# Start-up of the attention loop: issue of the first group's row DMAs across queues, timing of its maximum, lead length, and order of cuts against sums

A Trainium2 kernel in raw Bass, reviewed for correctness before it was run.

## The reference

~~~python
import numpy as np
import jax
import jax.numpy as jnp
def _softmax(x, axis=-1):
    return jax.nn.softmax(x, axis=axis)
def _gelu(x):
    return jax.nn.gelu(x, approximate=True)
def _silu(x):
    return jax.nn.silu(x)
def _sigmoid(x):
    return jax.nn.sigmoid(x)
def _layernorm(x, axis=-1, eps=1e-05):
    m = jnp.mean(x, axis=axis, keepdims=True)
    v = jnp.var(x, axis=axis, keepdims=True)
    return (x - m) / jnp.sqrt(v + eps)
def _scatter_add(tgt, idx, src, axis=0):
    return tgt.at[idx].add(src)
def _segment_sum(src, seg, n):
    return jax.ops.segment_sum(src, seg, n)
kernel_name = 'mk_macaron_d1_jaxref_r8_e3f896'
def setup_inputs(seed: int=0):
    np.random.seed(seed)
    _w = jnp.asarray
    def _L0_attn_setup():
        import jax, jax.numpy as jnp
        import numpy as np
        B, S, HID = (2, 256, 128)
        NH = 16
        HD = HID // NH
        BASE = 10000.0
        def rotate_half(x):
            x1, x2 = jnp.split(x, 2, axis=-1)
            return jnp.concatenate((-x2, x1), axis=-1)
        key = jax.random.key(seed)
        ks = jax.random.split(key, 9)
        sc = 1.0 / np.sqrt(HID)
        inp = {'x': jax.random.normal(ks[0], (B, S, HID), dtype=jnp.float32), 'wq': jax.random.normal(ks[1], (HID, HID), dtype=jnp.float32) * sc, 'bq': jnp.zeros((HID,), dtype=jnp.float32), 'wk': jax.random.normal(ks[2], (HID, HID), dtype=jnp.float32) * sc, 'bk': jnp.zeros((HID,), dtype=jnp.float32), 'wv': jax.random.normal(ks[3], (HID, HID), dtype=jnp.float32) * sc, 'bv': jnp.zeros((HID,), dtype=jnp.float32), 'wo': jax.random.normal(ks[4], (HID, HID), dtype=jnp.float32) * sc, 'bo': jnp.zeros((HID,), dtype=jnp.float32)}
        return inp
    _L0_attn_in = _L0_attn_setup()
    def _L0_ffn_setup():
        import jax, jax.numpy as jnp
        import numpy as np
        EPS = 1e-06
        LN_EPS = 1e-05
        def _absmean_core(W):
            gamma = jnp.mean(jnp.abs(W)) + EPS
            Ws = W / gamma
            Wq = jnp.sign(Ws) * jnp.minimum(jnp.round(jnp.abs(Ws)), 1.0)
            return (Wq, gamma)
        @jax.custom_vjp
        def absmean(W):
            return _absmean_core(W)[0]
        def _absmean_fwd(W):
            Wq, gamma = _absmean_core(W)
            return (Wq, gamma)
        def _absmean_bwd(gamma, g):
            return (g / gamma,)
        absmean.defvjp(_absmean_fwd, _absmean_bwd)
        def layernorm(x, w, b, eps=LN_EPS):
            mu = jnp.mean(x, axis=-1, keepdims=True)
            var = jnp.mean((x - mu) ** 2, axis=-1, keepdims=True)
            return (x - mu) * jax.lax.rsqrt(var + eps) * w + b
        key = jax.random.key(seed)
        k1, k2, k3 = jax.random.split(key, 3)
        d, h = (128, 512)
        B, T = (8, 256)
        return {'x': jax.random.normal(k1, (B, T, d), jnp.float32), 'W_fc': jax.random.normal(k2, (h, d), jnp.float32), 'ln_w': jnp.ones((h,), jnp.float32), 'ln_b': jnp.zeros((h,), jnp.float32), 'W_proj': jax.random.normal(k3, (d, h), jnp.float32)}
    _L0_ffn_in = _L0_ffn_setup()
    _d = {'L0_attn_x': _L0_attn_in['x'], 'L0_attn_wq': _L0_attn_in['wq'], 'L0_attn_bq': _L0_attn_in['bq'], 'L0_attn_wk': _L0_attn_in['wk'], 'L0_attn_bk': _L0_attn_in['bk'], 'L0_attn_wv': _L0_attn_in['wv'], 'L0_attn_bv': _L0_attn_in['bv'], 'L0_attn_wo': _L0_attn_in['wo'], 'L0_attn_bo': _L0_attn_in['bo'], 'L0_ffn_W_fc': _L0_ffn_in['W_fc'], 'L0_ffn_ln_w': _L0_ffn_in['ln_w'], 'L0_ffn_ln_b': _L0_ffn_in['ln_b'], 'L0_ffn_W_proj': _L0_ffn_in['W_proj']}
    _x0 = _d['L0_attn_x']
    _d['L0_attn_x'] = jax.random.normal(jax.random.fold_in(jax.random.key(seed), 1), (1, 2048, 128), dtype=_x0.dtype)
    del _x0
    return _d
def reference(L0_attn_x, L0_attn_wq, L0_attn_bq, L0_attn_wk, L0_attn_bk, L0_attn_wv, L0_attn_bv, L0_attn_wo, L0_attn_bo, L0_ffn_W_fc, L0_ffn_ln_w, L0_ffn_ln_b, L0_ffn_W_proj):
    def _L0_attn_ref(x, wq, bq, wk, bk, wv, bv, wo, bo):
        import jax, jax.numpy as jnp
        import numpy as np
        B, S, HID = (2, 256, 128)
        NH = 16
        HD = HID // NH
        BASE = 10000.0
        def rotate_half(x):
            x1, x2 = jnp.split(x, 2, axis=-1)
            return jnp.concatenate((-x2, x1), axis=-1)
        b, s, _ = x.shape
        def proj(w, bias):
            return (x @ w.T + bias).reshape(b, s, NH, HD).transpose(0, 2, 1, 3)
        q = proj(wq, bq)
        k = proj(wk, bk)
        v = proj(wv, bv)
        inv_freq = 1.0 / BASE ** (jnp.arange(0, HD, 2, dtype=jnp.float32) / HD)
        t = jnp.arange(s, dtype=jnp.float32)
        freqs = jnp.einsum('i,j->ij', t, inv_freq)
        emb = jnp.concatenate((freqs, freqs), axis=-1)
        cos = jnp.cos(emb)[None, None]
        sin = jnp.sin(emb)[None, None]
        q = q * cos + rotate_half(q) * sin
        k = k * cos + rotate_half(k) * sin
        scores = jnp.einsum('bhqd,bhkd->bhqk', q, k) / np.sqrt(HD).astype(np.float32)
        attn = jax.nn.softmax(scores, axis=-1)
        out = jnp.einsum('bhqk,bhkd->bhqd', attn, v)
        out = out.transpose(0, 2, 1, 3).reshape(b, s, HID)
        return out @ wo.T + bo
    def _L0_ffn_ref(x, W_fc, ln_w, ln_b, W_proj):
        import jax, jax.numpy as jnp
        import numpy as np
        EPS = 1e-06
        LN_EPS = 1e-05
        def _absmean_core(W):
            gamma = jnp.mean(jnp.abs(W)) + EPS
            Ws = W / gamma
            Wq = jnp.sign(Ws) * jnp.minimum(jnp.round(jnp.abs(Ws)), 1.0)
            return (Wq, gamma)
        @jax.custom_vjp
        def absmean(W):
            return _absmean_core(W)[0]
        def _absmean_fwd(W):
            Wq, gamma = _absmean_core(W)
            return (Wq, gamma)
        def _absmean_bwd(gamma, g):
            return (g / gamma,)
        absmean.defvjp(_absmean_fwd, _absmean_bwd)
        def layernorm(x, w, b, eps=LN_EPS):
            mu = jnp.mean(x, axis=-1, keepdims=True)
            var = jnp.mean((x - mu) ** 2, axis=-1, keepdims=True)
            return (x - mu) * jax.lax.rsqrt(var + eps) * w + b
        h = jnp.einsum('btd,hd->bth', x, absmean(W_fc))
        h = jax.nn.gelu(h, approximate=False)
        h = layernorm(h, ln_w, ln_b)
        return jnp.einsum('bth,dh->btd', h, absmean(W_proj))
    x = L0_attn_x
    x = x + 0.5 * _L0_ffn_ref(_layernorm(x, axis=-1), L0_ffn_W_fc, L0_ffn_ln_w, L0_ffn_ln_b, L0_ffn_W_proj)
    x = x + _L0_attn_ref(_layernorm(x, axis=-1), L0_attn_wq, L0_attn_bq, L0_attn_wk, L0_attn_bk, L0_attn_wv, L0_attn_bv, L0_attn_wo, L0_attn_bo)
    x = x + 0.5 * _L0_ffn_ref(_layernorm(x, axis=-1), L0_ffn_W_fc, L0_ffn_ln_w, L0_ffn_ln_b, L0_ffn_W_proj)
    return x
_drawn_inputs = setup_inputs
def setup_inputs(seed=0):
    import zlib
    import numpy as np
    out = dict(_drawn_inputs(seed))
    spreads = {'L0_attn_bq': (0.0, 0.8),
     'L0_attn_bk': (0.0, 0.8),
     'L0_attn_bv': (0.0, 0.8),
     'L0_attn_bo': (0.0, 0.8),
     'L0_ffn_ln_w': (1.0, 0.2),
     'L0_ffn_ln_b': (0.0, 0.1)}
    factors = {'L0_attn_wq': 8.0, 'L0_attn_wk': 8.0, 'L0_attn_wv': 3.562, 'L0_attn_wo': 3.195}
    for name, (base, spread) in spreads.items():
        noise = np.random.default_rng([zlib.crc32(name.encode()), seed]).standard_normal(out[name].shape)
        drawn = base * np.exp(spread * noise) if base else spread * noise
        out[name] = jnp.asarray(drawn.astype(out[name].dtype))
    for name, factor in factors.items():
        out[name] = (out[name] * factor).astype(out[name].dtype)
    return out
~~~

## The kernel before

This version passed the check below.

Parts that the change does not touch are left out, as marked.

~~~python
from contextlib import ExitStack
import numpy as np
import concourse.bass as bass
from concourse import mybir
F32 = mybir.dt.float32
BF16 = mybir.dt.bfloat16
ALU = mybir.AluOpType
ACT = mybir.ActivationFunctionType
AX = mybir.AxisListType
P = 128
S = 2048
D = 128
H = 512
NH = 16
HD = D // NH
NT = S // P
CT = 4
NC = NT // CT
CS = CT * P
KH = H // P
LN_EPS = 1e-5
ABS_EPS = 1e-6
Q_PART = (0, 1, 0, 1, 2, 0)
K_PART = (0, 1, 1, 0, 0, 2)
HR = 64
R_QK = len(Q_PART) * HD
R_ALL = R_QK + 3
PAIRS = NH // 2
SCALE = float(1.0 / np.sqrt(np.float32(HD)))
VW = 2 * HD
VCOLS = NH * VW + 32 - VW
A_STEP = CT * NC
B_STEP = 2 * NT
QH = CS // 2
PV_LAG = 2
LEAD_FIRST = 31
LEAD = 25
LEAD_STEP = 64
CUTS_FIRST = 11
FILL_FROM = 8
FILL_MORE = 14
PRING = 16
NG = NC * PAIRS
UNITS = NG * A_STEP
TOP_AT = 1
CUT_AT = 3
REC_AT = 6
OUT_AT = 2
ROW_DMAS = 4
OD_DMAS = 4
TURNS = ((0, 0), (1, 0), (0, 1), (1, 1), (0, 2), (0, 3), (1, 2), (1, 3))
ORDER = [(g, q, kb) for g, kb in TURNS for q in range(CT)]
ORDER += [(g, u % CT, u // CT) for g in range(2, NG) for u in range(A_STEP)]
LAST_OF = [max(n for n, (of, _, _) in enumerate(ORDER) if of == g) for g in range(NG)]
WIDE_FROM = (2 * (UNITS - LEAD) + 3) // 4 * 4
WIDE = 5
WIDE_OUT_AT = 6
LATE = {(NG - 2, 19): ("O", 0), (NG - 2, 23): ("O", 1), (NG - 2, 31): ("O", 2),
        (NG - 1, 11): ("F", 0), (NG - 1, 15): ("F", 1), (NG - 1, 23): ("F", 2), (NG - 1, 27): ("H", 0)}
WARM = 7
W_DMAS = 9
QK_SEQ = ("K0", "Q0", "K1", "K2", "K3")
UNIT_SEQ = (("K0", 0), ("K0", 1), ("Q0", 0), ("Q0", 1), ("K1", 0), ("K1", 1), ("K2", 0), ("Q1", 0),
            ("K2", 1), ("Q1", 1), ("K3", 0), ("K3", 1), ("Q2", 0), ("Q2", 1), ("Q3", 0), ("Q3", 1))
UNIT_BANK = (3, 2, 3, 2, 2, 3, 7, 4, 5, 6, 4, 6, 7, 4, 6, 7)
XT_BANK = (2, 3, 2, 3, 2, 3, 6, 7)
V_BANK = (4, 5, 5, 5)
PLACE_SEQ = (("K0", 0), ("Q0", 0), ("K0", 1), ("Q0", 1), ("K1", 0), ("K1", 1), ("K2", 0), ("K2", 1), ("K3", 0), ("K3", 1))
PLACE_BANK = (4, 6, 4, 6, 4, 6, 4, 6, 4, 6)
PARTS = 3
Q_STEPS = 3
Q_DMAS = len(Q_PART)
C_EXP = 3
C_ONE = 1
C_RING = PRING // 2
def rope_tables():
    inv = (1.0 / 10000.0 ** (np.arange(0, HD, 2, dtype=np.float32) / np.float32(HD))).astype(np.float32)
    ang = (np.arange(S, dtype=np.float32)[:, None] * inv[None, :]).astype(np.float32).astype(np.float64)
    cos = np.concatenate([np.cos(ang), np.cos(ang)], 1)
    sin = np.concatenate([-np.sin(ang), np.sin(ang)], 1)
    both = np.stack([cos, sin], 0).astype(np.float32)
    both = np.broadcast_to(both.reshape(2, S, 1, HD), (2, S, NH, HD)).reshape(2, S, P)
    return np.ascontiguousarray(both.transpose(2, 0, 1))
def macaron(nc, x, wq, bq, wk, bk, wv, bv, wo, bo, w_fc, ln_w, ln_b, w_proj, out):
    rope_dram = nc.inline_tensor(rope_tables(), name="rope_tables").ap()
    q_dram = nc.dram_tensor("q_bounce", [NC - 1, P, 3, CS], BF16, kind="Internal").ap()
    k_dram = nc.dram_tensor("part_bounce", [len(QK_SEQ), P // 2, 3, CS], BF16, kind="Internal").ap()
    ones_dram = nc.inline_tensor(np.full((3, PAIRS // 2, S // 2), 0x3F803F80, np.uint32).view(np.float32), name="ones_rows").ap()
    recip_dram = nc.dram_tensor("recip_bounce", [NC - 1, P, CS // HD], F32, kind="Internal").ap()
    with ExitStack() as ctx:
        def sb(name, shape, dt=F32):
            return ctx.enter_context(nc.sbuf_tensor(name, shape, dt))
        def sem(name):
            return ctx.enter_context(nc.semaphore(name))
        ps = ctx.enter_context(nc.psum_tensor("ps", [P, 8, 512], F32))
        psb = ps[:, :, :].bitcast(BF16)
        FC, TP = 0, 7
        PR = (4, 6)
        TB, MB, WB = 4, 5, 6
        A0, EXP, PO = 0, (4, 5, 7), 6
        X = sb("X", [P, NT, D])
        X1 = sb("X1", [P, NT, D])
        X2 = sb("X2", [P, NT, D])
        Y = X1
        XB = sb("XB", [P, NT, D])
        ring = sb("ring", [P, PRING, CS])
        hid = (ring[:, 0:KH, :], ring[:, 3 * KH:4 * KH, :])
        sq = ring[:, KH:2 * KH, :]
        sqsum = ring[:, 2 * KH:2 * KH + 2, :]
        XT = ring[:, 2 * KH + 2:2 * KH + 4, :]
        xn = sb("xn", [P, 2, CT, D])
        st = sb("st", [P, NT, 6])
        mv = sb("mv", [P, NT, 2])
        ve = sb("ve", [P, NT])
# ... lines 115 to 143 left out
        WT = sb("WT", [P, 2, D])
        WQK = sb("WQK", [P, 2, 2, D])
# ... lines 146 to 159 left out
        KT = sb("KT", [P, PAIRS, S], BF16)
        QT = sb("QT", [P, PAIRS, S], BF16)
        XF = QT[:, 0:2, :].rearrange("p j n -> p (j n)").bitcast(F32)
        OT = X[:, :, :].rearrange("p t d -> p (t d)")
        OD = rope[:, :, 0:2 * CS].rearrange("p k (c n) -> p c k n", c=2)
# ... lines 165 to 172 left out
        mp = sb("mp", [P, 2, 32], BF16)
        mrow = sb("mrow", [P, 2, 32], BF16)
        outT = sb("outT", [P, 2, QH])
        dense = sb("dense", [P, 2, CS // HD])
# ... lines 177 to 238 left out
        q_in = [[sem(f"q_in{h}_{c}") for c in range(1, NC)] for h in range(2)]
        m_in = [[sem(f"m_in{h}_{j}") for j in range(PAIRS)] for h in range(2)]
        a_ready = sem("a_ready")
        a_free = sem("a_free")
# ... lines 243 to 248 left out
        mp_ready = sem("mp_ready")
        rows_ready = sem("rows_ready")
        o_out = [[sem(f"o_out{h}_{x}") for x in range(2)] for h in range(2)]
        od_rec = sem("od_rec")
        rec_out = sem("rec_out")
        rec_in = sem("rec_in")
        ot_ready = sem("ot_ready")
        turned = sem("turned")
        taken = sem("taken")
        o_ready = sem("o_ready")
        y_ready = sem("y_ready")
        y_out = sem("y_out")
        y_half = sem("y_half")
        block = ctx.enter_context(nc.Block())
        def row_slots(h, j, c, a):
            to = QT[HR * h + R_QK:HR * h + R_ALL, j, c * CS:(c + 1) * CS]
            return to.rearrange("r (q a n) -> r q a n", q=CT, a=4)[:, :, a, :]
        def sum_rows(h, kind, half, g):
            j, c = g % PAIRS, g // PAIRS
            r, to = 64 * h + 32 * half + HD * kind, 64 * h + HD * j
            if kind and c < NC - 1:
                n = HD // 2
                return (dense[to + n * half:to + n * (half + 1), c % 2, :],
                        outT[r:r + 1, g % 2, :].rearrange("r (x n) -> r x n", x=n))
            return (OD[to:to + HD, c % 2, kind, half * QH:(half + 1) * QH], outT[r:r + HD, g % 2, :])
        def q_slots(h, c, r):
            at = q_dram[c - 1].rearrange("(j h d) s n -> h d j s n", h=2, d=HD)
            return QT[HR * h + HD * r:HR * h + HD * (r + 1), :, c * CS:(c + 1) * CS], at[h][:, :, Q_PART[r], :]
        def half_slots(h, s, r):
            n, c = "QK".index(QK_SEQ[s][0]), int(QK_SEQ[s][1])
            at = k_dram[s].rearrange("(j h d) s n -> h d j s n", h=2, d=HD)
            return ((QT, KT)[n][HR * h + HD * r:HR * h + HD * (r + 1), PAIRS // 2:PAIRS, c * CS:(c + 1) * CS],
                    at[h][:, :, (Q_PART, K_PART)[n][r], :])
        def unit_bank(x, k):
            return UNIT_BANK[UNIT_SEQ.index((x, k))]
        def unit_emptied(x, k):
            before = UNIT_SEQ[:UNIT_SEQ.index((x, k)) + 1]
            if x in QK_SEQ:
                return unit_turned, sum(y in QK_SEQ for y, _ in before)
            return unit_kept, sum(y not in QK_SEQ for y, _ in before)
        def place_emptied(x, par):
            return place_ev, PLACE_SEQ.index((x, par)) + 1
        def place_bank(x, par):
            return PLACE_BANK[PLACE_SEQ.index((x, par))]
        def fc_bank(n, k):
            return FC + ((n * KH + k) % 2 if n < NC else k)
        def hid_of(n):
            return hid[n % 2 if n < NC else 0]
        def late_tiles(bank):
            return ps[:, bank, :].rearrange("p (t d) -> p t d", t=CT)
        def o_tiles(c):
            return late_tiles(A0 + c % 2 if c < NC - 1 else TP)
        def f_tiles(c):
            return late_tiles((A0 + 1, A0, A0 + 1, PR[0])[c])
        def exp_bank(n):
            if n < WIDE_FROM:
                return EXP[n % C_EXP]
            i = (n - WIDE_FROM) % WIDE
            return EXP[(WIDE_FROM + i) % C_EXP] if i < C_EXP else A0 + i - 1
        def chunk(t, c):
            return t[:, bass.ds(c * CT, CT), :]
        @block.sync
        def _(sp):
            tokens = x.rearrange("a (t p) d -> p (a t) d", p=P)
            sp.dma_start(wfc_n[:, :, :], w_fc.rearrange("(k p) d -> p k d", p=P)).then_inc(wf_in, 16)
            sp.dma_start(X[:, 0:CT, :], tokens[:, 0:CT, :]).then_inc(x0_in, 16)
            sp.dma_start(wpj_n[:, :], w_proj).then_inc(wp_in, 16)
            sp.dma_start(X[:, CT:NT, :], tokens[:, CT:NT, :]).then_inc(x_in, 16)
            sp.wait_ge(x_in, 16)
            sp.wait_ge(w_in, 16 * W_DMAS)
            for n in range(2):
                sp.dma_start(rope[:, n, :], rope_dram[:, n, :]).then_inc(rope_in, 16)
            for h in range(2):
                sp.dma_start(KT[HR * h + R_QK:HR * h + R_ALL, PAIRS // 2:PAIRS, :].bitcast(F32), ones_dram).then_inc(k_ones_in, 16)
            def rows(g):
                j, c = g % PAIRS, g // PAIRS
                sp.wait_ge(rows_ready, g + 1)
                for a in range(4):
                    sp.dma_start(row_slots(0, j, c, a), mrow[32 * a:32 * a + 3 * CT, g % 2, :])\
                        .then_inc(m_in[0][j], 16)
            def sums(g):
                sp.wait_ge(po_free, g + C_ONE + 1)
                if g >= 2 * PAIRS and g % PAIRS == 0:
                    sp.wait_ge(ot_ready, g // PAIRS - 1)
                for kind in range(2):
                    for half in range(2):
                        to, at = sum_rows(0, kind, half, g)
                        sp.dma_start(to, at).then_inc(o_out[0][g % 2], 16)
            def spread(c):
                sp.wait_ge(od_rec, c + 1)
                sp.dma_start(recip_dram[c], dense[:, c % 2, :]).then_inc(rec_out, 16)
                sp.wait_ge(rec_out, 16 * (c + 1))
                whole = recip_dram[c].rearrange("(g s) n -> g (s n)", s=HD)
                sp.dma_start(OD[:, c % 2, 1, :], whole.unsqueeze(1).broadcast_to([NH, HD, CS])).then_inc(rec_in, 16)
            def q_bounce(c):
                sp.wait_ge(q_step, 7 * c)
                sp.dma_start(q_dram[c - 1], q_cut[:, :, :]).then_inc(q_out, 16)
            def q_scatter(c, first):
                sp.wait_ge(q_out, 16 * c)
                for r in range(first, first + Q_DMAS // 2):
                    to, at = q_slots(0, c, r)
                    sp.dma_start(to, at).then_inc(q_in[0][c - 1], 16)
            def half_bounce(s):
                sp.wait_ge(cut2, s + 1)
                sp.dma_start(k_dram[s], parts[s % PARTS][P // 2:P, :, :]).then_inc(half_out[s], 16)
            def half_scatter(s):
                sp.wait_ge(half_out[s], 16)
                for r in range(Q_DMAS):
                    to, at = half_slots(0, s, r)
                    sp.dma_start(to, at).then_inc(half_in[0][s], 16)
            half_bounce(0)
            half_bounce(1)
            half_scatter(0)
            half_scatter(1)
            for s in range(2, len(QK_SEQ)):
                half_bounce(s)
                half_scatter(s)
            rows(0)
            for g in range(NG):
                if g < CUTS_FIRST:
                    rows(g + 1)
                if g:
                    sums(g - 1)
                if CUTS_FIRST <= g < NG - 1:
                    rows(g + 1)
                if g > PAIRS and g % PAIRS == 3:
                    spread(g // PAIRS - 1)
                c = g // Q_STEPS
                if 1 <= c < NC:
                    if g % Q_STEPS == 0:
                        q_bounce(c)
                    else:
                        q_scatter(c, Q_DMAS // 2 * (g % Q_STEPS - 1))
            sums(NG - 1)
            y_rows = out.rearrange("a (t p) d -> p (a t) d", p=P)
            for c in range(NC - 1):
                sp.wait_ge(y_ready, c + 1)
                sp.dma_start(y_rows[:, c * CT:(c + 1) * CT, :], chunk(Y, c)).then_inc(y_out, 16)
            sp.wait_ge(y_half, 1)
            sp.dma_start(y_rows[:, NT - CT:NT - CT // 2, :], Y[:, NT - CT:NT - CT // 2, :]).then_inc(y_out, 16)
            sp.wait_ge(y_out, 16 * (NC + 1))
        @block.gpsimd
        def _(pool):
            g = nc.gpsimd
            for free, credit in ((p_ready, C_EXP), (pv_done, C_RING), (po_free, C_ONE)):
                pool.sem_inc(free, credit)
            g.memset(ident[:, :], 0.0)
            g.memset(identb[:, :], 0.0)
            g.memset(place[:, :, :, :, :], 0.0)
            g.memset(mp[:, :, :], 0.0).then_inc(ident0, 1)
            pool.wait_ge(ident0, 1)
            g.affine_select(out=ident[:, :], in_=ident[:, :], compare_op=ALU.not_equal, fill=1.0, base=0,
                            pattern=[[-1, P]], channel_multiplier=1).then_inc(made, 1)
# ... lines 402 to 461 left out
            def q_piece(c, piece):
# ... lines 463 to 469 left out
                elif piece == 1:
# ... lines 471 to 474 left out
                    g.tensor_tensor(a, a, b, ALU.add).then_inc(q_step, 1)
                else:
                    pool.wait_ge(q_step, done + 4)
                    g.tensor_tensor(q_cut[:, 1, :], a, q_cut[:, 0, :], ALU.subtract).then_inc(q_step, 1)
# ... lines 479 to 486 left out
            MSTEPS = 4
            def cut_max(i):
# ... lines 489 to 499 left out
                if i >= 2:
                    pool.wait_ge(rows_ready, i - 1)
                step(g.tensor_tensor(parts[:, :, 0, :], zero, whole, ALU.subtract))
                step(g.tensor_tensor(left, whole, parts[:, :, 0, :], ALU.add))
# ... lines 504 to 507 left out
            def rows(i):
                j, c = i % PAIRS, i // PAIRS
                pool.wait_ge(rows_ready, i + 1)
                for a in range(4):
                    g.dma_start(row_slots(1, j, c, a), mrow[32 * a + 3 * CT:32 * a + 6 * CT, i % 2, :])\
                        .then_inc(m_in[1][j], 16)
            def sums(i):
                pool.wait_ge(po_free, i + C_ONE + 1)
# ... lines 516 to 538 left out
            for i in range(NG):
                if i == NG - 1:
                    for c in range(NC - 1):
                        ln_scale(2, c, c)
                if i < CUTS_FIRST:
                    cut_max(i + 1)
                    rows(i + 1)
                if i:
                    sums(i - 1)
                if CUTS_FIRST <= i < NG - 1:
                    cut_max(i + 1)
                    rows(i + 1)
# ... lines 551 to 569 left out
        def _(dve):
# ... lines 571 to 580 left out
            def norm_rows(which, src, c, b):
# ... lines 582 to 585 left out
                for i in range(CT):
                    last = v.tensor_scalar(xl[:, c // 2, c % 2, i, :] if which == 2 else xn[:, n % 2, i, :], rows_of(src, c, i),
                                           mv[:, b * CT + i, 0:1], rs[:, b * CT + i:b * CT + i + 1],
                                           ALU.subtract, ALU.mult)
# ... lines 590 to 636 left out
            def add_squares(n):
                for k in range(1, KH):
# ... lines 639 to 641 left out
                    if k > 1:
                        dve.drain()
                    last = v.tensor_tensor(sqsum[:, n % 2, :], sqsum[:, n % 2, :] if k > 1 else sq[:, 0, :], sq[:, k, :],
                                           ALU.add)
                last.then_inc(sq_ready, 1)
# ... lines 647 to 709 left out
            norm1(0)
            update(1)
            stats1(1)
            dve.wait_ge(rope_in, 32)
            dve.wait_ge(xb_ready, NC)
            turned_half("K0", 0)
            turned_half("K0", 1)
            add_squares(2)
            norm1(1)
            turned_sum("K0")
            variance(2)
            turned_half("Q0", 0)
            rest("K0")
            update(2)
            turned_half("Q0", 1)
            stats1(2)
            turned_sum("Q0")
            add_squares(3)
            rest("Q0")
            last_part("K0")
            variance(3)
            turned_half("K1", 0)
            turned_half("K1", 1)
            update(3)
            turned_sum("K1")
            last_part("Q0")
            stats1(3)
            norm1(2)
            rest("K1")
            norm1(3)
            def row_max(n):
                g, q, kb = ORDER[n]
                bank = A0 + 2 * (n % 2)
                dve.wait_ge(a_ready, n + 1)
                v.tensor_reduce(mh[:, g % 2, :, q, kb], ps[:, bank:bank + 2, :], AX.X, ALU.max)\
                    .then_inc(a_free, 1)
            def whole_max(i):
                dve.wait_ge(a_free, LAST_OF[i] + 1)
                if i:
                    dve.wait_ge(mp_ready, i)
                v.tensor_reduce(top[:, :], mh[:, i % 2, :, :, :].rearrange("p h q n -> p (h q) n"), AX.X, ALU.max)\
                    .then_inc(top_ready, 1)
            def max_rows(i):
                dve.wait_ge(mp_ready, i + 1)
                if i >= 2:
                    for h in range(2):
                        dve.wait_ge(m_in[h][(i - 2) % PAIRS], 16 * ROW_DMAS * ((i - 2) // PAIRS + 1))
                v.transpose(mrow[:, i % 2, :], mp[:, i % 2, :]).then_inc(rows_ready, 1)
            def reciprocals(c):
                for h in range(2):
                    for x in range(2):
                        dve.wait_ge(o_out[h][x], 16 * OD_DMAS * (c + 1) * PAIRS // 2)
                sums = dense[:, c % 2, :] if c < NC - 1 else OD[:, c % 2, 1, :]
                v.reciprocal(sums, sums).then_inc(od_rec, 1)
            for n in range(UNITS):
                row_max(n)
                if n == 0:
                    last_part("K1")
                    turned_half("K2", 0)
                if n == 2:
                    turned_half("K2", 1)
                if n == 3:
                    turned_sum("K2")
                if n == 6:
                    rest("K2")
                    turned_half("K3", 0)
                if n == 8:
                    turned_half("K3", 1)
                if n == 9:
                    turned_sum("K3")
                    last_part("K2")
                if n == 12:
                    rest("K3")
                if n == 15:
                    last_part("K3")
                if n - TOP_AT in LAST_OF:
                    whole_max(LAST_OF.index(n - TOP_AT))
                if n - CUT_AT in LAST_OF:
                    max_rows(LAST_OF.index(n - CUT_AT))
                g, u = n // A_STEP, n % A_STEP
                if g > PAIRS and g % PAIRS == 3 and u == REC_AT:
                    reciprocals(g // PAIRS - 1)
            whole_max(NG - 1)
            max_rows(NG - 1)
            def take(c):
                dve.wait_ge(turned, c + 1)
                v.tensor_copy(XF[:, c * CS:(c + 1) * CS].rearrange("p (t d) -> p t d", t=CT), f_tiles(c)).then_inc(taken, 1)
            def output_chunk(c):
                dve.wait_ge(o_ready, c + 1)
                v.tensor_tensor(chunk(X2, c), o_tiles(c), chunk(X2, c), ALU.add).then_inc(x2_ready, 1)
                dve.wait_ge(x2_ready, c + 1)
                row_stats(X2, c, c)
            dve.wait_ge(x2_bias, NC)
            for c in range(NC - 1):
                output_chunk(c)
            dve.wait_ge(b_ready, (NG - 4) * B_STEP)
            for c in range(NC - 1):
                norm_rows(2, X2, c, c)
                if c:
                    take(c - 1)
            take(NC - 2)
            reciprocals(NC - 1)
            dve.wait_ge(od_rec, NC)
            v.tensor_tensor(OT[:, (NC - 1) * CS:NC * CS], OD[:, (NC - 1) % 2, 0, :], OD[:, (NC - 1) % 2, 1, :],
                            ALU.mult).then_inc(ot_ready, 1)
            add_squares(NC)
            output_chunk(NC - 1)
            variance(NC)
            norm_rows(2, X2, NC - 1, NC - 1)
            update(NC)
            add_squares(NC + 1)
            take(NC - 1)
            variance(NC + 1)
            update(NC + 1)
            add_squares(NC + 2)
            variance(NC + 2)
            add_squares(NC + 3)
            update(NC + 2)
            variance(NC + 3)
            update(NC + 3)
        @block.scalar
        def _(act):
            a = nc.scalar
            act.dma_start(lnw[:, :], ln_w.rearrange("(k p) -> p k", p=P), allow_slow_non_contiguous=True)\
                .then_inc(fold_w_in, 16)
            act.dma_start(lnb[:, :], ln_b.rearrange("(k p) -> p k", p=P), allow_slow_non_contiguous=True)\
                .then_inc(w_in, 16)
            for n, w in enumerate((wq, wk, wv, wo)):
                act.dma_start(w_n[:, n, :], w).then_inc(w_in, 16)
            for n, b in enumerate((bq, bk, bv, bo)):
                act.dma_start(biasB[:, n, :], b.partition_broadcast(P)).then_inc(w_in, 16)
            act.wait_ge(consts, 1)
            a.activation(table[:, 0:1], half_neg[:, 0:1], ACT.Gelu)
            act.wait_ge(consts, 2)
            chosen = stacked[:, :].rearrange("p (a h d) -> p a h d", a=2, h=2)
            for n in range(2):
                for r in range(len(Q_PART)):
                    to = place[:, n, (Q_PART, K_PART)[n][r], :, :].rearrange("p a (h n) -> p a h n", h=2)
                    a.copy(to[:, :, :, HD * r:HD * (r + 1)], chosen)
            half = HD // 2
            def set_up():
                act.wait_ge(w_in, 16 * W_DMAS)
                for k in range(KH):
                    a.activation(lnbB[:, k, :], ones[:, :], ACT.Copy, scale=lnb[:, k:k + 1])
                for n in range(2):
                    at, to = (t[:, n, :].rearrange("p (h d) -> p h d", d=HD) for t in (biasB, biasR))
                    a.copy(to[:, :, 0:half], at[:, :, half:HD])
                    a.copy(to[:, :, half:HD], at[:, :, 0:half])
                a.copy(wo_n[:, :].rearrange("p (h j d) -> p h j d", h=2, j=PAIRS),
                       w_n[:, 3, :].rearrange("p (j h d) -> p h j d", j=PAIRS, h=2)).then_inc(act_setup, 1)
            def take_xt(n):
                act.wait_ge(xt_done, n + 1)
                if n < NC:
                    a.copy(XF[:, n * CS:(n + 1) * CS], ps[:, XT_BANK[n], :]).then_inc(xt_ready, 1)
                else:
                    if n >= NC + 2:
                        c = n - NC - 2
# ... lines 867 to 869 left out
            def gelu(n, k):
                act.wait_ge(fc_ready, n * KH + k + 1)
                back = 2 if n < NC else 1
                if n >= back:
                    if k == 0:
# ... lines 875 to 917 left out
            def put(x, par):
                c, bank = int(x[1]), place_bank(x, par)
                act.wait_ge(placed, PLACE_SEQ.index((x, par)) + 1)
                at = ps[:, bank:bank + 2, :]
                if x[0] == "K":
                    a.activation(KT[:, par:par + 3:2, c * CS:(c + 1) * CS], at, ACT.Identity, bias=k_ones[:, 3:4])\
                        .then_inc(place_ev, 1)
                else:
                    a.copy(QT[:, par:par + 3:2, c * CS:(c + 1) * CS], at).then_inc(place_ev, 1)
            def values(c):
                act.wait_ge(v_ready, c + 1)
                act.wait_ge(v_set, 1)
                a.copy(Vx[:, c * CT:(c + 1) * CT, 0:NH * VW].rearrange("p t (h n) -> p t h n", n=VW)[:, :, :, 0:HD],
                       ps[:, V_BANK[c], :].rearrange("p (t h n) -> p t h n", t=CT, n=HD)).then_inc(v_free, 1)
            gelus(0)
            take_xt(1)
            square(0, 0)
            square(0, 1)
            gelu(1, 0)
            square(0, 2)
            square(0, 3)
            gelu(1, 1)
            copy_weights()
            take_xt(2)
            gelu(1, 2)
            gelu(1, 3)
            squares(1)
            gelu(2, 0)
            take_xt(3)
            square(2, 0)
            gelu(2, 1)
            gelu(2, 2)
            square(2, 1)
            take_xt(4)
            gelu(2, 3)
            square(2, 2)
            square(2, 3)
            gelu(3, 0)
            first_cut("K0")
            gelu(3, 1)
            square(3, 0)
            square(3, 1)
            gelu(3, 2)
            gelu(3, 3)
            square(3, 2)
            square(3, 3)
            first_cut("Q0")
            take_xt(5)
            second_cut("K0")
            second_cut("Q0")
            values(0)
            values(1)
            first_cut("K1")
            put("K0", 0)
            put("Q0", 0)
            take_xt(6)
            second_cut("K1")
            put("K0", 1)
            put("Q0", 1)
            keep(1, 0)
            keep(1, 1)
            take_xt(7)
            first_cut("K2")
            put("K1", 0)
            put("K1", 1)
            second_cut("K2")
            values(2)
            keep(2, 0)
            keep(2, 1)
            values(3)
            first_cut("K3")
            keep(3, 0)
            second_cut("K3")
            put("K2", 0)
            keep(3, 1)
            put("K2", 1)
            put("K3", 0)
            put("K3", 1)
            def exp_tile(g, k):
                n = g * B_STEP + k
                act.wait_ge(b_ready, n + 1)
                if k % 2 == 0:
                    act.wait_ge(pv_done, n // 2 + 1)
                a.activation(ring[:, n % PRING, :], ps[:, exp_bank(n), :], ACT.Exp, scale=SCALE).then_inc(p_ready, 1)
            def take_out(g):
                act.wait_ge(pv_done, (g + 1) * NT + C_RING)
                if g >= 2:
                    for h in range(2):
                        act.wait_ge(o_out[h][g % 2], 16 * OD_DMAS * (g // 2))
                a.copy(outT[:, g % 2, :], ps[:, PO, 0:QH]).then_inc(po_free, 1)
            for g in range(NG):
                for k in range(B_STEP):
                    exp_tile(g, k)
                    if g and k == (OUT_AT if g * B_STEP < WIDE_FROM else WIDE_OUT_AT):
                        take_out(g - 1)
            take_out(NG - 1)
            for n in range(NC, 2 * NC):
                gelus(n)
                squares(n)
            act.wait_ge(y_ready, NC)
            act.dma_start(out.rearrange("a (t p) d -> p (a t) d", p=P)[:, NT - CT // 2:NT, :], Y[:, NT - CT // 2:NT, :])\
                .then_inc(y_out, 16)
        @block.tensor
        def _(pe):
            t = nc.tensor
            def put_xt(n, *emptied):
                pe.wait_ge(xn_ready, n + 1)
                for event, count in emptied:
                    pe.wait_ge(event, count)
                for i in range(CT):
                    last = t.transpose(ps[:, XT_BANK[n], i * P:(i + 1) * P], xn[:, n % 2, i, :], ident[:, :])
                last.then_inc(xt_done, 1)
            def expand_block(n, k):
                c = n % NC
                if n >= NC:
                    pe.wait_ge(h_ready, (n - 1) * KH + k + 1)
                elif n * KH + k >= 2:
                    pe.wait_ge(h_ready, n * KH + k - 1)
                if n < NC and k == 0:
                    pe.wait_ge(xt_ready, n + 1)
                t.matmul(ps[:, fc_bank(n, k), :], WfcT[:, k * P:(k + 1) * P], XF[:, c * CS:(c + 1) * CS],
                         start=True, stop=True).then_inc(fc_ready, 1)
            def expand(n):
                for k in range(KH):
                    expand_block(n, k)
            def warm(n, bank):
                for _ in range(n):
                    t.matmul(ps[:, bank, 0:H], identb[:, :], warm_in[:, :], start=True, stop=True)
            def sum_abs(n):
                pe.wait_ge(abs_sum, n + 1)
                t.matmul(ps[:, MB, n:n + 1], ones[:, :], asum[:, n:n + 1], start=True, stop=True).then_inc(abs_all, 1)
            def turn_ternary(n):
                pe.wait_ge(tern_ready, n + 1)
                for k in range(KH):
                    last = t.transpose(psb[:, TB, n * H + k * P:n * H + (k + 1) * P], tern[:, n, k * P:(k + 1) * P],
                                       identb[:, :])
                last.then_inc(tern_turned, 1)
            def other_weights():
                pe.wait_ge(act_setup, 1)
                pe.wait_ge(fold_in, 2)
                for k in range(KH):
                    t.matmul(ps[:, MB, P:2 * P], lnbB[:, k, :], WpT[:, k, :], start=(k == 0), stop=(k == KH - 1))
                for k in range(KH):
                    t.matmul(ps[:, MB, 2 * P:3 * P], ones[:, :], WpS[:, k, :], start=(k == 0), stop=(k == KH - 1))
                for n in range(2):
                    for k in range(2):
                        at = 3 * P + 32 * (2 * n + k)
                        last = t.transpose(ps[:, MB, at:at + 32], (biasB, biasR)[k][0:32, n, :], ident[0:32, 0:32])
                last.then_inc(folded, 1)
                for n in range(4):
                    last = t.transpose(ps[:, WB, n * P:(n + 1) * P], w_n[:, n, :] if n < 3 else wo_n[:, :], ident[:, :])
                last.then_inc(w_turned, 1)
            def out_tile(i, parity):
                bank = PR[parity] + i // 2
# ... lines 1072 to 1119 left out
            def max_mm(m):
# ... lines 1121 to 1125 left out
                if x == 0:
                    if n >= 2:
                        pe.wait_ge(a_free, n - 1)
                    elif n == 0:
                        pe.wait_ge(h_ready, NC * KH)
                    else:
                        pe.wait_ge(*unit_emptied("K1", 1))
                    if g < 2 and q == 0:
                        pe.wait_ge(place_ev, max(PLACE_SEQ.index((y, g)) for y in ("Q0", f"K{kb}")) + 1)
                    if g == PAIRS // 2 and q == 0:
                        for y in ("Q0", f"K{kb}") if kb == 0 else (f"K{kb}",):
                            for part in range(2):
                                pe.wait_ge(half_in[part][QK_SEQ.index(y)], 16 * Q_DMAS)
# ... lines 1139 to 1146 left out
            def exp_mm(g, k):
# ... lines 1148 to 1150 left out
                if k == 0:
                    for x in range(2):
                        pe.wait_ge(m_in[x][j], (c + 1) * 16 * ROW_DMAS)
                    if g == PAIRS // 2:
                        pe.wait_ge(k_ones_in, 32)
# ... lines 1156 to 1178 left out
            def late(kind, c):
# ... lines 1180 to 1189 left out
                elif kind == "H":
                    pe.wait_ge(taken, 2)
                    expand_block(NC, 0)
                else:
                    pe.wait_ge(xn_ready, c + 2 * NC + 1)
                    if c == NC - 1:
# ... lines 1196 to 1199 left out
            def maximum(n):
                if FILL_FROM <= n < LEAD_FIRST:
                    if n >= 2:
                        pe.wait_ge(a_free, n - 1)
                    warm(1 if n < FILL_MORE else 2, A0 + 2 * (n % 2))
                max_mm(2 * n)
                max_mm(2 * n + 1)
# ... lines 1207 to 1301 left out
            place_first("K3", 1, place_emptied("K2", 1))
            for n in range(23, LEAD_FIRST):
                maximum(n)
            lead = LEAD_FIRST
            for g in range(NG):
                for k in range(B_STEP):
# ... lines 1308 to 1347 left out
_INS = ['L0_attn_x', 'L0_attn_wq', 'L0_attn_bq', 'L0_attn_wk', 'L0_attn_bk', 'L0_attn_wv', 'L0_attn_bv',
        'L0_attn_wo', 'L0_attn_bo', 'L0_ffn_W_fc', 'L0_ffn_ln_w', 'L0_ffn_ln_b', 'L0_ffn_W_proj']
_OUTS = [((1, S, D), 'float32')]
def kernel(**inputs):
# ... lines 1352 to 1357 left out
    for name in _INS:
        a = _np.ascontiguousarray(inputs[name])
        arrays[f"in_{name}_dram"] = a
        args.append(nc.dram_tensor(f"in_{name}_dram", a.shape, _mybir.dt.from_np(a.dtype), kind="ExternalInput").ap())
    for i, (shape, dtype) in enumerate(_OUTS):
        dt = _mybir.dt.from_np(_np.dtype(dtype))
        args.append(nc.dram_tensor(f"out_{i}_dram", shape, dt, kind="ExternalOutput").ap())
# ... lines 1365 to 1368 left out
~~~

## The change

The change shortens the gap before the first exponential tile. Group 0's maximum is reduced and transposed one unit earlier. Its small row DMAs into `QT` are spread over more queues, with the scalar queue taking slots 2 and 3. The tensor engine enters the main loop after 29 maximum units instead of 31. From group 2 on, the sync and gpsimd queues serve the previous group's sums before the next group's rows.

~~~diff
--- before.py
+++ after.py
@@ -32,12 +32,12 @@
 A_STEP = CT * NC
 B_STEP = 2 * NT
 QH = CS // 2
 PV_LAG = 2
-LEAD_FIRST = 31
+LEAD_FIRST = 29
 LEAD = 25
 LEAD_STEP = 64
-CUTS_FIRST = 11
+CUTS_FIRST = 2
 FILL_FROM = 8
 FILL_MORE = 14
 PRING = 16
 NG = NC * PAIRS
@@ -322,9 +322,9 @@
                 sp.dma_start(KT[HR * h + R_QK:HR * h + R_ALL, PAIRS // 2:PAIRS, :].bitcast(F32), ones_dram).then_inc(k_ones_in, 16)
             def rows(g):
                 j, c = g % PAIRS, g // PAIRS
                 sp.wait_ge(rows_ready, g + 1)
-                for a in range(4):
+                for a in range(2 if g == 0 else 4):
                     sp.dma_start(row_slots(0, j, c, a), mrow[32 * a:32 * a + 3 * CT, g % 2, :])\
                         .then_inc(m_in[0][j], 16)
             def sums(g):
                 sp.wait_ge(po_free, g + C_ONE + 1)
@@ -781,11 +781,15 @@
                 if n == 12:
                     rest("K3")
                 if n == 15:
                     last_part("K3")
-                if n - TOP_AT in LAST_OF:
+                if n == LAST_OF[0]:
+                    whole_max(0)
+                if n == LAST_OF[0] + CUT_AT - TOP_AT:
+                    max_rows(0)
+                if n - TOP_AT in LAST_OF[1:]:
                     whole_max(LAST_OF.index(n - TOP_AT))
-                if n - CUT_AT in LAST_OF:
+                if n - CUT_AT in LAST_OF[1:]:
                     max_rows(LAST_OF.index(n - CUT_AT))
                 g, u = n // A_STEP, n % A_STEP
                 if g > PAIRS and g % PAIRS == 3 and u == REC_AT:
                     reciprocals(g // PAIRS - 1)
@@ -992,8 +996,12 @@
             keep(3, 1)
             put("K2", 1)
             put("K3", 0)
             put("K3", 1)
+            act.wait_ge(rows_ready, 1)
+            for a4 in range(2, 4):
+                for h in range(2):
+                    act.dma_start(row_slots(h, 0, 0, a4), mrow[32 * a4 + 3 * CT * h:32 * a4 + 3 * CT * (h + 1), 0, :])                        .then_inc(m_in[h][0], 16)
             def exp_tile(g, k):
                 n = g * B_STEP + k
                 act.wait_ge(b_ready, n + 1)
                 if k % 2 == 0:
~~~

## The check

The check is the build for the chip, then a run in the instruction-level simulator with its race detector on. The run must end, and the outputs must be finite and agree with the reference within bounds. The ways it can end:

A. it passes
B. a data race: two accesses to the same memory (SBUF, PSUM or DRAM) that nothing orders, a PSUM bank conflict among them
C. a semaphore race: a wait that different increments can meet, or an increment or clear that is not ordered with a wait and can change what the wait sees
D. deadlock or hang: instructions wait on each other for ever, whether the build finds the cycle, the simulator stops, or the run times out
E. NaN or inf turns up in an output or on the way
F. wrong values: finite, but they differ from the reference by more than the check allows
G. a read of memory that was never written or still holds another tile's data, or an access out of bounds
H. the build refuses the kernel: no space, an operand or instruction that the hardware rules do not allow, or a check of the builder such as low-precision accumulation
I. the chip stops the program with an error

## The review, before the run

**Row DMAs of group 0 (highest risk).** The destinations are `row_slots(h, 0, 0, a)` for two halves `h` and four slots `a`. The consumer is `exp_mm(0, 0)`, which waits `pe.wait_ge(m_in[x][j], (c + 1) * 16 * ROW_DMAS)`, that is 64 on each half.

- Half 0: SP now issues `a` = 0, 1 through `range(2 if g == 0 else 4)`, and ACT issues `a` = 2, 3. That is 4 × 16 = 64 with every slot written once, so it is safe.
- Half 1: ACT also issues `a` = 2, 3, because its loop runs `for h in range(2)`. The gpsimd `rows(i)` still reads `for a in range(4)` and is not in the diff.
- The gpsimd loop only calls `rows(i + 1)`, so its call for group 0 is in lines not shown. The earlier version passed with 64 on `m_in[1][0]`, so some code there already wrote all four half-1 slots. That code is unchanged and does not depend on the two altered constants.

Half 1 therefore gets six DMAs, and slots 2 and 3 are each written twice. The source is the same: gpsimd reads `mrow[32 * a + 3 * CT:32 * a + 6 * CT, 0, :]`, and ACT reads `32 * a4 + 3 * CT * h` with `h` = 1. Both copies are released by the same `rows_ready >= 1`. ACT waits for no gpsimd DMA, and gpsimd waits for no ACT DMA. Two unordered queues write the same bytes of `QT`. Equal values do not order the writes.

**Count on `m_in[1][0]`.** It reaches 96 against a wait of 64, so any four of the six DMAs release the tensor engine. A duplicate can still be writing `QT` while `exp_mm` reads it. At group 8 the wait is 128. The count starts that round at 96, so two of the four new DMAs satisfy it. `max_rows(2)` relies on the same count before it overwrites `mrow[:, 0]`. The semaphore fault is real too, but the fifth completion cannot arrive before at least one slot has been written twice. The memory conflict should surface first.

**DVE schedule.** `LAST_OF[0]` is 23 and `LAST_OF[1]` is 31. `whole_max(0)` now follows `row_max(23)` and waits `a_free >= 24`, which the same engine has just raised. `max_rows(0)` runs at n = 25 and waits for `mp_ready >= 1`. The `LAST_OF[1:]` tests neither repeat nor drop a group. Safe.

**ACT wait.** `act.wait_ge(rows_ready, 1)` comes after `put("K3", 1)`. It needs maximum units up to 25, and the tensor engine issues units through 28 before the main loop. Unit 28 needs `place_ev` 10, which that last `put` supplies. ACT previously blocked on `b_ready`, which itself needed the rows. No new cycle.

**`LEAD_FIRST = 29`.** Group 0's rows need unit 25. Group 1's need unit 34, and the lead at group 1 is at least 16 + 25 = 41. Safe.

**`CUTS_FIRST = 2`.** From group 2, `rows(g + 1)` waits behind `sums(g - 1)`, which needs `take_out(g - 1)` at step 2 of group g. DVE stops for `cut_max(g + 1)`, which gpsimd also runs behind `sums(g - 1)`, at unit 16g + 34. The tensor engine is near 16g + 25 to 16g + 29 when group g starts, so `take_out` is reached. Groups from 11 on already ran in this order. The `dense`, `OD` and `q_bounce` waits are unchanged. Safe.

**Shapes and numerics.** The ACT slices are 12 partitions by 32 bf16 columns, as in the existing DMAs. Plain copies are allowed on this queue. No arithmetic changes, and the joined `.then_inc` line is valid Python.

The place that deserves the least trust is the half-1 share of ACT's new loop beside the untouched gpsimd `rows`.

A 7%, B 66%, C 20%, D 3%, E 1%, F 1%, G 1%, H 1%, I 0%

Forecast: B.

## The result

The version failed with a data race.

~~~text
RaceCondition: Single-core race (core 0)
WRITE(QT) without proper synchronization with prior op WRITE(QT) that updates m_in1_0 to 48, but this WRITE only waited on m_in1_0 >= 0. Both are SDMA packets (numbered per (queue, engine) ring, over the whole run, in the order their producers registered them): prior is packets on SWDGE queue 0 (qPoolDynamic) engines 6,7,8 (#32 on engine 0); current is packets on HWDGE queue of Activation (qActDynamicHW) engines 0,1,2 (#11 on engine 0): different DMA queues, and nothing but a waited semaphore orders packets across queues. Remedy: wait the earlier DMA's semaphore before issuing the later one.
Prior Instruction I-615 :  PL DMACopy out=[dt.bfloat16@QT_set+1835072:[[16384, 3], [128, 4], [1, 32]]] in=[dt.bfloat16@mrow_set+4864:[[64, 12], [1, 1], [1, 32]]] queue=qPoolDynamic mode=Copy oob_is_err=True cce_op=AluOpType.bypass single_packet=False ant_dge_precooked=False  update:S[m_in1_0]+=16
Current Instruction I-3346 : ACT DMACopy out=[dt.bfloat16@QT_set+1835072:[[16384, 3], [128, 4], [1, 32]]] in=[dt.bfloat16@mrow_set+4864:[[64, 12], [1, 1], [1, 32]]] queue=qActDynamicHW mode=Copy oob_is_err=True cce_op=AluOpType.bypass single_packet=False ant_dge_precooked=False  update:S[m_in1_0]+=16
~~~

## The repair

A later version passed the same check. Against the failing version:

~~~diff
--- before.py
+++ after.py
@@ -992,21 +992,20 @@
             first_cut("K3")
             keep(3, 0)
             second_cut("K3")
             put("K2", 0)
             keep(3, 1)
             put("K2", 1)
             put("K3", 0)
             put("K3", 1)
             act.wait_ge(rows_ready, 1)
-            for a4 in range(2, 4):
-                for h in range(2):
-                    act.dma_start(row_slots(h, 0, 0, a4), mrow[32 * a4 + 3 * CT * h:32 * a4 + 3 * CT * (h + 1), 0, :])                        .then_inc(m_in[h][0], 16)
+            for part in range(2, 4):
+                act.dma_start(row_slots(0, 0, 0, part), mrow[32 * part:32 * part + 3 * CT, 0, :]).then_inc(m_in[0][0], 16)
             def exp_tile(g, k):
                 n = g * B_STEP + k
                 act.wait_ge(b_ready, n + 1)
                 if k % 2 == 0:
                     act.wait_ge(pv_done, n // 2 + 1)
                 a.activation(ring[:, n % PRING, :], ps[:, exp_bank(n), :], ACT.Exp, scale=SCALE).then_inc(p_ready, 1)
             def take_out(g):
                 act.wait_ge(pv_done, (g + 1) * NT + C_RING)
                 if g >= 2:
~~~

## Why

**The fault.** The scalar queue's new loop writes bytes that the gpsimd queue already writes:

`for a4 in range(2, 4):`
`for h in range(2):`

The body writes `row_slots(h, 0, 0, a4)` and increments `m_in[h][0]`. For `h` = 0 this completes a split, since SP was cut to `range(2 if g == 0 else 4)`. For `h` = 1 nothing was given up. The gpsimd `rows(i)` still runs `for a in range(4)` and writes `row_slots(1, j, c, a)`. Its call for group 0 is in lines left out, but the message shows that it ran.

**Reading the message.**
- A row of `QT` holds `PAIRS * S` = 8 × 2048 = 16384 elements. The offset 1835072 is 112 × 16384 + 64.
- Partition 112 is `HR + R_QK` = 64 + 48, so the half is 1. Column 64 is slot `a` = 2 at 32 columns each.
- A row of `mrow` holds 64 elements, and 4864 / 64 = 76 = 32 × 2 + 3 × 4, with parity 0. That is again `a` = 2, half 1, group 0.
- Both instructions carry the same source and destination patterns. The Pool DMA is the third of its four, which is why it brings `m_in1_0` to 48. The ACT DMA is the second in its loop (`a4` = 2, `h` = 1).

**Order of events.** Both DMAs are released by `rows_ready` reaching 1. ACT waits for nothing else there, and in particular not for `m_in[1][0]`, so the tool says it "only waited on m_in1_0 >= 0". The two run on different DMA queues and neither waits for the other's completion, so nothing orders the two writes. The pair at `a` = 3 has the same defect.

**The count behind it.** `m_in[1][0]` gets 6 × 16 = 96 where `exp_mm` waits for 64 at group 0.
- Four completions out of six can release the tensor engine. The 64 can also be made up of early increments of several DMAs, and then slots 0 and 1 need not have landed.
- `max_rows(2)` uses the same threshold before it overwrites `mrow[:, 0, :]`.
- The surplus of 32 stays. At groups 8, 16 and 24 the waits are 128, 192 and 256, and two of the four new DMAs satisfy each.

The run stopped at the first conflict and shows none of this.

**The repair.** ACT now issues only `row_slots(0, 0, 0, part)` for `part` 2 and 3, with `.then_inc(m_in[0][0], 16)`. Half 0 is two DMAs from SP and two from ACT, 64 in all. Half 1 is four from gpsimd, also 64. Every slot has one writer and every threshold equals its full count, so this cures both the overlap and the surplus.

Dropping the `h` loop is what does it. Renaming `a4` to `part` and closing the gap before `.then_inc` have no effect. `LEAD_FIRST = 29`, `CUTS_FIRST = 2`, the earlier `whole_max(0)` and `max_rows(0)`, the SP range and `act.wait_ge(rows_ready, 1)` are untouched by the repair and passed with it, so none of them is at fault.

**Not settled.** Whether the surplus would also have been reported, or would have changed output values, was not run.

## On a chip

The reported pair alone writes equal bytes from one source, so that overlap need not spoil a value; the surplus of 32 on `m_in[1][0]` can do harm, by releasing `exp_mm` before rows of `QT` have landed or `max_rows` while `mrow` is still being read. The Trainium skill's page "DMA: Bandwidth & Descriptors" says that DMAs on the SDMA engines are ordered only by waiting for a completion semaphore, and that early completions of one DMA can fill the count of another that shares the semaphore. No chip run is shown, so how often this would happen is open.

## The review in hindsight

The review was right, on the memory and on the letter. The deciding step was to count writers per slot and per half rather than to trust the split: "Half 1 therefore gets six DMAs, and slots 2 and 3 are each written twice." It inferred the hidden gpsimd call for group 0 from the earlier version having passed with a wait of 64. It then refused to let equal data stand in for order: "Equal values do not order the writes."

It also weighed the semaphore surplus against the overlap and correctly expected the overlap to be reported first.

One consequence was understated. At group 0 it says that "A duplicate can still be writing `QT` while `exp_mm` reads it." Its own count allows worse: the increments of all six DMAs share one semaphore, so early ones can make up the 64, and slots 0 and 1 may not have landed at all.

## What to carry to other kernels

When work is moved from one queue to another, list every slot with its writers, and check that each slot the new queue takes was given up by the old one, for every half or part the loop covers. Then add up the increments on each completion semaphore and compare the sum with every wait on it, later rounds included, because a surplus can weaken every wait from that round on. Two unordered DMAs that write the same place are still a race when the values are equal, so check that the later one is issued behind a wait, direct or through a chain, that cannot pass before the earlier one's full completion count has arrived.
